# A change to a kernel

A Trainium2 kernel in raw Bass. Each change is traced through the code before it is run; then its result is given, and at the end why.

## The inputs

From the reference program:

~~~python
kernel_name = 'mk_gnn_resnorm_d4_gnn_r32_3d069d'
~~~

The reference program's inputs, by name, type and shape:

~~~text
x: float32 [3125, 96]
src: int32 [103125]
dst: int32 [103125]
edge_type_8: int32 [103125]
L0_gnn_gamma: float32 [11]
L1_gnn_qW: float32 [96, 96]
L1_gnn_kW: float32 [96, 96]
L1_gnn_vW: float32 [96, 96]
L2_gnn_weights: float32 [2, 8, 8, 12, 12]
L2_gnn_loop_w: float32 [2, 96, 96]
L2_gnn_bias: float32 [2, 96]
L3_gnn_W0: float32 [2, 96, 96]
L3_gnn_b0: float32 [2, 96]
L3_gnn_W1: float32 [2, 96, 96]
L3_gnn_b1: float32 [2, 96]
L3_gnn_W2: float32 [2, 192, 96]
L3_gnn_b2: float32 [2, 96]
~~~

## The kernel

This version passes the check below. Parts that the changes do not touch are left out, as marked.

~~~python
import math
from contextlib import ExitStack
import concourse.bass as bass
from concourse import mybir
F32 = mybir.dt.float32
F16 = mybir.dt.float16
BF16 = mybir.dt.bfloat16
I32 = mybir.dt.int32
U16 = mybir.dt.uint16
I16 = mybir.dt.int16
ALU = mybir.AluOpType
ACT = mybir.ActivationFunctionType
AX_X = mybir.AxisListType.X
P = 128
N = 3125
D = 96
NT = -(-N // P)
NP = NT * P
LAST = N - (NT - 1) * P
E = 103125
GCH = 13
NCH = -(-E // (P * GCH)) * GCH
HP = P // 2
NHALF = 2 * NCH
GROW = NCH // GCH
QROW = NHALF // GCH
STEPS = 10
# ... lines 28 to 35 stand in the diff
H = 4
DH = D // H
HW = 32
R = 8
NB = 8
SUB = D // NB
QB = 400
NQB = NP // QB
# ... lines 44 to 50 left out
SLOTS = 3
# ... lines 52 to 54 left out
class Chain:
    def __init__(self, eng, sem):
        self.eng, self.sem, self.n = eng, sem, 0
    def __call__(self, ins):
        self.n += 1
        ins.then_inc(self.sem, 1)
        self.eng.wait_ge(self.sem, self.n)
        return self.n
def gnn_kernel(nc, a, out):
    with ExitStack() as top:
        def new_sb(ctx):
            return lambda name, shape, dt: ctx.enter_context(nc.sbuf_tensor(name, shape, dt))
        in_use = []
        def sem(name):
            in_use.append(nc.alloc_semaphore(name=name))
            return in_use[-1]
# ... lines 71 to 74 left out
        sb = new_sb(top)
# ... lines 76 to 79 left out
        table_dram = nc.dram_tensor("table_dram", [R * NP, 2 * D], F16, kind="Internal").ap()
        x = sb("x", [P, NT, D], F32)
        ident = sb("ident", [P, P], F32)
        NR = 4
        dacc = sb("dacc", [P, NT, NR], F32)
# ... lines 85 to 87 left out
        gather_tab = sb("gather_tab", [1, NT, 2], I32)
        flat = sb("flat", [P, NP], F32)
        HW2 = R * D // 2
        wqk = sb("wqk", [P, 2 * D], F32)
        w_qk = [wqk[0:D, k * D:(k + 1) * D] for k in range(2)]
# ... lines 93 to 95 left out
        qk_scale = sb("scale", [P, 2], F32)
        negs = sb("negs", [P, 1], F32)
        ct_ctx = ExitStack()
        ct = ct_ctx.enter_context(nc.sbuf_tensor("ct", [P, NT, NT, P], F16))
        l0_ctx = ExitStack()
        sb = new_sb(l0_ctx)
# ... lines 102 to 121 stand in the diff
        xone = sb("xone", [1, 1], F32)
        some = wqk[:, 64:64 + NT]
        deg = wqk[:, 89:89 + NT]
        identh = wqk[:, 0:64].bitcast(F16)
        with ExitStack() as ph:
            sb = new_sb(ph)
            s_in = sem("setup_in")
            s_pool = sem("setup_pool")
            s_dve = sem("setup_dve")
            s_pe = sem("setup_pe")
            s_tab = sem("setup_tab")
            words = lambda t, n: ct[0:QROW, t:t + 2, :, :].rearrange("p a s d -> p (a s d)").bitcast(F32)[:, 0:n]
            dst_cm = words(4, GCH * HP).bitcast(I32).rearrange("r (c p) -> r c p", p=HP)
            src_em, dst_em, typ_em = (ct[:, t:t + 1, :, :].rearrange("p a s d -> p (a s d)").bitcast(I32)[:, 0:NCH] for t in (6, 7, 8))
# ... lines 136 to 155 stand in the diff
                    e.dma_start(dst_em[:], a["dst_em"]).then_inc(s_dst, 16)
                    e.dma_start(src_em[:], a["src_em"]).then_inc(s_src, 16)
                    e.dma_start(typ_em, a["typ_em"]).then_inc(s_typ, 16)
                    e.dma_start(dst_cm, a["dst_cm"].rearrange("r c p -> (r c p)").rearrange("(q c p) -> q c p", c=GCH, p=HP)).then_inc(s_in, 16)
                    e.wait_ge(s_in, 16)
                    e.dma_start(x[:], a["x_pt"]).then_inc(s_x_in, 16)
                    e.dma_start(gam[:], a["gamma"].partition_broadcast(P)).then_inc(s_x_in, 16)
                    e.wait_ge(s_edge, 1)
                    e.wait_ge(s_pool, MARGINS)
                    late = NCHP + NCH
                    e.dma_start(edge_col[0:HP, NCHP:late], edge_col[HP:P, 0:NCH]).then_inc(s_shift, 16)
                    e.dma_start(edge_col[HP:P, NCHP:late - 1], edge_col[0:HP, 1:NCH]).then_inc(s_shift, 16)
                    e.dma_start(edge_sv[0:HP, NCHP:late, :].rearrange("p c k -> p (c k)"),
                                edge_sv[HP:P, 0:NCH, :].rearrange("p c k -> p (c k)")).then_inc(s_shift, 16)
                    e.dma_start(edge_sv[HP:P, NCHP:late - 1, :].rearrange("p c k -> p (c k)"),
                                edge_sv[0:HP, 1:NCH, :].rearrange("p c k -> p (c k)")).then_inc(s_shift, 16)
                    e.wait_ge(s_tab, 1)
                    e.dma_start(tile_tab[:], mi[:, :]).then_inc(s_in, 16)
                    e.wait_ge(s_in, 32)
                    e.wait_ge(s_x_in, 32)
                    e.wait_ge(s_shift, 64)
# ... lines 177 to 191 stand in the diff
                                      base=0, pattern=[[-1, P]], channel_multiplier=1))
                    c(e.tensor_copy(identh[:], ident[:]))
                    c(e.memset(padrow[:], 1.0))
                    c(e.affine_select(out=padrow[:], in_=padrow[:], compare_op=ALU.is_ge, fill=0.0,
                                      base=-N, pattern=[[P, NT]], channel_multiplier=1))
                @block.vector
                def _(e):
# ... lines 199 to 209 stand in the diff
                    c(e.tensor_copy(edge_sv[:, 0:NCH, 0], src_em[:]))
                    e.wait_ge(s_typ, 16)
                    e.tensor_scalar(edge_sv[:, 0:NCH, 1].bitcast(I16), typ_em, float(1 << 11), float(15 << 10), ALU.mult, ALU.add).then_inc(s_edge, 1)
                    e.wait_ge(s_in, 16)
# ... lines 214 to 229 stand in the diff
                    e.wait_ge(s_pe, 1)
                    c(e.tensor_reduce(mb[:, 0, :], turned[:, 0, :, 0:QROW], AX_X, ALU.max))
                    e.wait_ge(s_x_in, 32)
                    largest(0)
# ... lines 234 to 256 stand in the diff
                @block.tensor
# ... lines 258 to 265 stand in the diff
            c(e.tensor_scalar(power, bound, 2.0 ** -60, None, ALU.max))
            c(e.tensor_scalar(power.bitcast(I32), power.bitcast(I32), 0x7F800000, None, ALU.bitwise_and))
            c(e.tensor_scalar(scale.bitcast(I32), power.bitcast(I32), -1.0, float((254 + 14) << 23), ALU.mult, ALU.add))
        def load_relations(e, of, s_load):
            for g in range(NB):
                r0 = g * SUB
                for b in range(2):
                    e.dma_start(bd[r0:r0 + SUB, b, 0:HW2].rearrange("i (r c) -> i r c", c=D)[:, :, r0:r0 + SUB],
                                a["weights"][of, b * R // 2:(b + 1) * R // 2, g, :, :].rearrange("r i o -> i r o")).then_inc(s_load, 16)
            e.dma_start(bd[0:D, 0, HW2:], a["loop_w"][of]).then_inc(s_load, 16)
            e.dma_start(bd[D:D + 1, 0, HW2:], a["bias"][of:of + 1, :]).then_inc(s_load, 16)
        LOADS = 2 * NB + 2
        def load(e, ap, least, most):
            return nc.values_load(ap, engines=[e.engine], min_val=least, max_val=most,
# ... lines 280 to 286 stand in the diff
            sb = new_sb(ph)
            s_sel = sem("cnt_sel")
            s_code = sem("cnt_code")
# ... lines 290 to 295 stand in the diff
            s_row_out = sem("cnt_row_out")
            s_ct_out = sem("cnt_ct_out")
            s_stored = [sem(f"cnt_stored{k}") for k in range(2)]
            s_zero = sem("cnt_zero")
            s_prep, s_xt, s_xone, s_xall, s_xread, s_gtab, s_gtab_in = (
# ... lines 301 to 321 stand in the diff
                    e.reg_mov(r, 0)
                return regs
# ... lines 324 to 330 stand in the diff
                        for w in range(WPT):
# ... lines 332 to 354 stand in the diff
                            k = w % 2
                            e.reg_mov(free, past)
                            e.reg_mov(past, n)
# ... lines 358 to 372 stand in the diff
                        ts = PARTS[i]
                        e.wait_ge(s_turn_out, NR * ts.stop + 2)
                        c(e.tensor_reduce(deg[:, ts], dacc[:, ts, :], AX_X, ALU.add))
                        c(e.tensor_scalar(dinv[:, ts], deg[:, ts], 1.0, None, ALU.max))
                        c(e.tensor_scalar(some[:, ts], deg[:, ts], 1.0, None, ALU.min))
                        e.reciprocal(rdeg[:, ts], dinv[:, ts]).then_inc(s_sq, 1)
                    def rows_scaled(i):
# ... lines 380 to 382 left out
                        c(e.scalar_tensor_tensor(val[:, ts, :], x[:, ts, :], scale[:, 0:1],
                                                 dinv[:, ts].unsqueeze(2).to_broadcast([P, ts.stop - ts.start, D]), ALU.mult, ALU.mult))
                    def rows_split(i):
                        ts = PARTS[i]
                        c(e.tensor_copy(u[0][:, ts, 0, :], val[:, ts, :]))
                        c(e.tensor_tensor(u[0][:, ts, 1, :], val[:, ts, :], u[0][:, ts, 0, :], ALU.subtract))
                    with e.Fori(0, NT - 1) as t:
# ... lines 390 to 395 left out
                    e.wait_ge(s_used, e.snap(n) + 1)
# ... lines 397 to 402 left out
                    c(e.tensor_scalar(gc[:, 1:2], gc[:, 1:2], ROUND_UP, None, ALU.add))
                    c(e.tensor_scalar(gc[:, 1:2], gc[:, 1:2], -ROUND_UP, float(SLOTS), ALU.add, ALU.max))
                    c(e.tensor_copy(gi[:, 1:2], gc[:, 1:2]))
                    c(e.tensor_scalar(gc[:, 1:2], gc[:, 1:2], -float(GG), float(NCHG), ALU.mult, ALU.add))
                    c(e.tensor_scalar(gc[:, 0:1], gc[:, 0:1], gc[:, 1:2], None, ALU.min))
                    e.tensor_copy(gi[:, 0:1], gc[:, 0:1]).then_inc(s_gtab, 1)
# ... lines 409 to 414 left out
                def _(e):
                    e.sem_inc(s_used, 1)
                    e.wait_ge(s_zero, 1)
                    n = e.alloc_register("cnt_pe_done")
                    e.reg_mov(n, 0)
                    def window(t, w, groups, first):
                        b, k = w % RING, w % 2
                        before = max(v for v in range(w - WPT, w) if v % WPT % RING == b)
                        if first and w == 2:
                            e.wait_ge(s_xread, 1)
# ... lines 425 to 442 stand in the diff
                            e.wait_ge(s_out, t * WPT + WPT)
                        for s in range(*rounds[q]):
                            mm = e.transpose(turn[q % 2][:, s - rounds[q][0], :],
                                             ct[:, bass.ds(t, 1), s, :].rearrange("p o d -> p (o d)"), identh[:])
                        mm.then_inc(s_turn, 1)
                    def tile(t, first):
                        groups = groups_of(e, t)
                        for w in range(WPT):
                            window(t, w, groups, first)
                            if not first and w in turned_after:
                                turn_round(t - 1, turned_after[w])
                    e.sem_inc(s_turn_out, 2)
                    e.transpose(counts[0:1, 2, 0:P], xpart[:, 5:6], ident[:]).then_inc(s_xt, 1)
                    e.wait_ge(s_xone, 1)
                    e.matmul(codes[:, 2, 0:1], ones[:], xone[:], start=True, stop=True).then_inc(s_xall, 1)
                    tile(0, True)
                    with e.Fori(1, NT) as t:
                        tile(t, False)
                    for q in range(NR):
                        turn_round(NT - 1, q)
                @block.scalar
# ... lines 464 to 486 stand in the diff
                        e.wait_ge(s_turn, t * NR + (q + 1))
                        a0, a1 = rounds[q]
# ... lines 489 to 501 stand in the diff
                    tile(1, False, True)
                    with e.Fori(2, NT - 1) as t:
                        tile(t, False, False)
                    def root(i):
                        e.wait_ge(s_sq, i + 1)
# ... lines 507 to 513 stand in the diff
                            root(1)
                    root(2)
                @block.sync
                def _(e):
                    def tile(t, first):
                        for q in range(NQ):
                            if q == NQ - 1 and not first:
                                row(t - 1)
                            e.wait_ge(s_out, t * WPT + 2 * (q + 1))
                            e.dma_start(code_dram[bass.ds(t, 1), :, q, :, :].rearrange("o p s d -> (o p) (s d)"),
                                        stage[:, q % 2, :, :].rearrange("p s d -> p (s d)")).then_inc(s_stored[q % 2], 16)
                        e.dma_start(ct_dram[bass.ds(t, 1), :, :].rearrange("o p n -> (o p) n"),
                                    ct[:, bass.ds(t, 1), :, :].rearrange("p o s d -> p (o s d)")).then_inc(s_ct_out, 16)
                    def row(t):
                        e.wait_ge(s_turn_out, t * NR + (NR + 2))
                        e.dma_start(c_dram[bass.ds(t, 1), :, :].rearrange("o p n -> (o p) n"), crow).then_inc(s_row_out, 16)
                    tile(0, True)
                    with e.Fori(1, NT) as t:
# ... lines 532 to 538 left out
        def fill_and_load(e_block, name, dest, s_one, clear, load, more=None):
            @e_block.gpsimd
            def _(e):
                for k, tensor in enumerate(clear):
                    e.memset(tensor, 0.0).then_inc(s_one, 1)
                    e.wait_ge(s_one, k + 1)
                e.memset(dest[D:D + 1, :], 1.0).then_inc(s_one, 1)
                e.wait_ge(s_one, len(clear) + 1)
# ... lines 547 to 550 left out
            def _(e):
                if clear:
                    e.wait_ge(s_one, len(clear))
# ... lines 554 to 556 left out
        def norm_and_turn_phase(name, dest, clear, load, more=None):
            G = NT // 5
            tiles = lambda g: slice(5 * g, 5 * g + 5)
            with ExitStack() as ph:
# ... lines 561 to 563 left out
                banks = [ph.enter_context(nc.psum_tensor(f"{name}_bank{k}", [P, 8, P], F32)) for k in range(3)]
                s_dve, s_mean, s_sq, s_var, s_std, s_x, s_mm, s_out, s_one = (
                    sem(f"{name}_{k}") for k in ("dve", "mean", "sq", "var", "std", "x", "mm", "out", "one"))
                with nc.Block() as block:
# ... lines 568 to 588 left out
                    def _(e):
                        for i in range(G + 3):
# ... lines 591 to 601 left out
                            if i >= 3:
                                g = i - 3
                                e.wait_ge(s_mm, g + 1)
                                e.activation(dest[0:D, 5 * g * P:(5 * g + 5) * P],
                                             banks[g % 3][0:D, 0:5, :].rearrange("p a b -> p (a b)"), ACT.Copy).then_inc(s_out, 1)
                    @block.tensor
                    def _(e):
                        for g in range(G):
                            e.wait_ge(s_x, 5 * g + 5)
                            if g >= 3:
                                e.wait_ge(s_out, g - 2)
# ... lines 613 to 615 left out
        with ExitStack() as ph:
# ... lines 617 to 635 left out
            s_code = [sem(f"l0_code{k}") for k in range(2)]
            s_odd, s_fold, s_read, s_any = (sem("l0_" + k) for k in ("odd", "fold", "read", "any"))
            s_mean, s_nsq, s_var, s_std, s_dn, s_xn, s_mm, s_out = (
                sem("ln0_" + k) for k in ("mean", "sq", "var", "std", "dve", "x", "mm", "out"))
            RS = 5
# ... lines 641 to 644 left out
            s_pre, s_pre_in, s_wmax, s_wtop = (sem("pre_" + k) for k in ("zero", "in", "max", "top"))
            sums = [ph.enter_context(nc.psum_tensor(f"sums{k}", [P, 512], F32)) for k in range(RS)]
            turned = ph.enter_context(nc.psum_tensor("ln0_turned", [P, 8, P], F32))
            group = lambda g: slice(5 * g, 5 * g + 5)
            with nc.Block() as block:
                @block.sync
                def _(e):
# ... lines 652 to 656 left out
                    def load_code(t, c, read_before):
                        if read_before is not None:
                            e.wait_ge(s_read, read_before)
                        e.dma_start(code[:, c % 2, :].bitcast(U16), code_dram[bass.ds(t, 1), :, :, :, :].rearrange("o p q s d -> (o p) (q s d)")
                                    ).then_inc(s_code[c % 2], 16)
# ... lines 662 to 673 left out
                def _(e):
                    e.memset(wmax[:], 0.0).then_inc(s_pre, 1)
                    e.wait_ge(s_wmax, 2)
                    e.partition_all_reduce(wtop[:], wmax[:], P, bass.bass_isa.ReduceOp.max).then_inc(s_wtop, 1)
                    e.wait_ge(s_wtop, 1)
                @block.tensor
                def _(e):
                    e.sem_inc(s_u, NT)
                    e.sem_inc(s_free, RS)
                    def turn(g):
                        e.wait_ge(s_xn, 5 * g + 5)
                        if g:
                            e.wait_ge(s_out, g)
# ... lines 687 to 710 left out
                def _(e):
# ... lines 712 to 718 left out
                    def digits(c, k, before):
                        if k == 0:
                            e.wait_ge(s_code[c % 2], before * 8 + 16 * (c // 2 + 1))
# ... lines 722 to 730 left out
                    def any_digit():
# ... lines 732 to 737 left out
                        e.tensor_reduce(three_in[:], odd, AX_X, ALU.max).then_inc(s_any, 1)
# ... lines 739 to 743 left out
                    def tile(n, k, t, par, last):
# ... lines 745 to 747 left out
                        e.tensor_reduce(Sb, sums[t % RS][:, 0:2 * D].rearrange("p (k d) -> p d k", k=2),
                                        AX_X, ALU.add).then_inc(s_s, 1)
# ... lines 750 to 752 left out
                        if not last:
                            e.wait_ge(s_hi, n + 1)
                            e.scalar_tensor_tensor(new[:, t, 1, :], Sb, rdeg[:, t:t + 1], new[:, t, 0, :],
                                                   ALU.mult, ALU.subtract).then_inc(s_u, 1)
# ... lines 757 to 814 left out
                def _(e):
# ... lines 816 to 819 left out
                    def above_three(t, q, before):
                        s0, s1 = PIECE[q]
                        e.wait_ge(s_over, before)
                        e.activation(turned[:, 0:s1 - s0, :], ct[:, bass.ds(t, 1), s0:s1, :].rearrange("p o s d -> p (o s) d"),
                                     ACT.Relu, bias=minus3[:], accum_out=over[:, bass.ds(t, 1), q]).then_inc(s_over, 1)
                    def turned_out(g):
                        e.wait_ge(s_mm, g + 1)
                        e.activation(flat[0:D, 5 * g * P:(5 * g + 5) * P], turned[0:D, 0:5, :].rearrange("p a b -> p (a b)"),
                                     ACT.Copy).then_inc(s_out, 1)
# ... lines 829 to 856 left out
        def transpose_phase(name, source, dest, clear, load, relu=False):
            with ExitStack() as ph:
                s_mm, s_out, s_one = sem(name + "_mm"), sem(name + "_out"), sem(name + "_one")
                banks = [ph.enter_context(nc.psum_tensor(f"{name}_bank{k}", [P, 4, P], F32)) for k in range(4)]
                groups = [(g, min(NT, g + 4)) for g in range(0, NT, 4)]
                with nc.Block() as block:
# ... lines 863 to 872 left out
                    def _(e):
                        for n, (g0, g1) in enumerate(groups):
                            e.wait_ge(s_mm, n + 1)
                            turned = banks[n % 4][0:D, 0:g1 - g0, :].rearrange("p a b -> p (a b)")
# ... lines 877 to 881 left out
        sb = new_sb(rel_ctx)
# ... lines 883 to 888 left out
        with ExitStack() as ph:
# ... lines 890 to 895 left out
            low = [sb(f"low{k}", [D, NP], F16) for k in range(2)]
# ... lines 897 to 923 left out
            with ExitStack() as prep:
# ... lines 925 to 928 left out
                banks = [prep.enter_context(nc.psum_tensor(f"l1_bank{k}", [P, 512], F32)) for k in range(8)]
# ... lines 930 to 989 left out
            with ExitStack() as main:
# ... lines 991 to 1005 left out
                with nc.Block() as block:
# ... lines 1007 to 1028 left out
                    def _(e):
# ... lines 1030 to 1040 left out
                        def sums(b, j):
                            e.wait_ge(s_pr, b * NT + (j + 1 + UR))
                            if j == 0:
                                e.wait_ge(s_acc, b + 1)
                            for h in range(H):
                                mm = e.matmul(acc[h * HW:(h + 1) * HW, 0:QC], v[:, j, h, :], pr[j % UR][:, h, :],
                                              start=(j == 0), stop=(j == NT - 1), skip_group_check=True)
                            mm.then_inc(s_pv, 1)
# ... lines 1049 to 1127 left out
        with ExitStack() as ph:
# ... lines 1129 to 1132 left out
            ones = sb("ones", [2, P], F32)
# ... lines 1134 to 1137 left out
            MR = 4
# ... lines 1139 to 1143 left out
            base = sb("base", [P, NT], F32)
# ... lines 1145 to 1151 left out
            zero = sb("zero", [P, 512], F16)
# ... lines 1153 to 1156 left out
            weight = sb("weight", [P, 1], F32)
# ... lines 1158 to 1162 left out
            src_em, dst_em, typ_em = (scratch[:, k * NCH:(k + 1) * NCH] for k in range(3))
# ... lines 1164 to 1179 left out
            for layer in range(2):
# ... lines 1181 to 1187 left out
                def relation_mask(e, t, r):
                    up = 10 - 2 * r
                    turned = mask[:, r % MR, :, :].rearrange("p s d -> p (s d)").bitcast(I32)
                    words = code[:, t % SLOTS, :, :, :].rearrange("p q s d -> p (q s d)").bitcast(I32)
# ... lines 1192 to 1195 left out
                halves = lambda t, k: tab[:, t, :, k * D:(k + 1) * D].rearrange("p (b r) d -> p b r d", b=2)
# ... lines 1197 to 1203 left out
                s_dve, s_most, s_mt, s_diag, s_mp, s_sc = (sem(nm + k) for k in ("tdve", "most", "most_t", "diag", "most_p", "sc"))
# ... lines 1205 to 1230 left out
                if layer == 0:
                    with ExitStack() as ph:
# ... lines 1233 to 1237 left out
                        bank = ph.enter_context(nc.psum_tensor("ln1_bank", [P, 8, 512], F32))
                        table = [bank[:, 2 * k:2 * k + 2, :] for k in range(3)]
                        att = five(table[2]).rearrange("p (t h c) -> p t h c", h=H, c=HW)
                        turned = five(bank[:, 6:8, :])
# ... lines 1242 to 1244 left out
                        s_att, s_read, s_mean, s_sq, s_var, s_std, s_x, s_one = (
# ... lines 1246 to 1403 left out
                else:
                    with ExitStack() as tb:
                        bank = tb.enter_context(nc.psum_tensor("ht1_bank", [P, 8, 512], F32))
                        table = [bank[:, 2 * k:2 * k + 2, :] for k in range(3)]
                        turned = [five(bank[:, 4:6, :]), five(bank[:, 6:8, :])]
# ... lines 1409 to 1471 left out
                with ExitStack() as ga:
                    s_free, s_acc = (sem(nm + k) for k in ("free", "acc"))
                    s_oh, s_idx, s_g, s_used, s_rest = (sem(nm + k) for k in ("oh", "idx", "g", "used", "rest"))
# ... lines 1475 to 1480 left out
                    bank = ga.enter_context(nc.psum_tensor(nm + "bank", [P, 8, 512], F32))
# ... lines 1482 to 1495 left out
                    def chunk_at(e, first, group):
                        return nc.s_assert_within(e.snap(first + group * GG), 0, NCHG - GG,
                                                  skip_runtime_bounds_check_because="the table's first chunk leaves room for all groups")
# ... lines 1499 to 1502 left out
                    with nc.Block() as block:
# ... lines 1504 to 1511 left out
                        def _(e):
# ... lines 1513 to 1535 left out
                            for g in range(GT):
                                first = first_chunk(e, g)
# ... lines 1538 to 1546 left out
                        def _(e):
# ... lines 1548 to 1560 left out
                            def products(g, k):
                                for j in range(GG):
                                    mm = e.matmul(gacc[g % 2], goh[:, k, j, :], ggot[:, k, j, :], start=(k == 0 and j == 0), stop=False,
                                                  skip_group_check=True)
# ... lines 1565 to 1582 left out
                            def irregular_edges():
                                for b in range(NRB):
                                    e.matmul(rest[:, b, 0:5 * D], zero[:, 0:P], zero[:, 0:5 * D], start=True, stop=False,
                                             skip_group_check=True)
# ... lines 1587 to 1605 left out
                        def _(e):
# ... lines 1607 to 1625 left out
                            past = [counter(e, f"dve_past{k}", 0) for k in range(2)]
# ... lines 1627 to 1631 left out
                            def rest_added(b):
                                for t in range(5 * b, min(TD, 5 * b + 5)):
                                    ins = e.scalar_tensor_tensor(goal[:, t, :], rest[:, b, (t % 5) * D:(t % 5 + 1) * D], rds[:, t:t + 1],
                                                                 goal[:, t, :], ALU.mult, ALU.add)
                                ins.then_inc(s_rest, 1)
                            def one_hots(g, first, at, k, n):
# ... lines 1638 to 1640 left out
                                for j in range(GG):
                                    ins = e.tensor_scalar(goh[:, k, j, :], lane[:], grel[:, k, j:j + 1], 2.0 ** -14,
# ... lines 1643 to 1689 left out
        ct = ct_ctx.enter_context(nc.sbuf_tensor("ct_again", [P, NT, NT, P], F16))
        with ExitStack() as ph:
# ... lines 1692 to 1722 left out
            RS = 3
# ... lines 1724 to 1738 left out
                s_one, s_wt, s_wc, s_wm, s_wo = (sem(nm + k) for k in ("one", "wt", "wc", "wm", "wo"))
# ... lines 1740 to 2106 left out
~~~

## The check

Each version is built for the chip and then run in the instruction-level simulator with its race detector on. The run must end, and the outputs must be finite and agree with the reference within bounds. A version can fail by a data race, a semaphore race, a deadlock, NaN or inf, wrong values, a read of memory that it has not written, or a refusal by the build. The simulator fills memory that was never written with NaN and refuses most reads of bytes that still belong to an earlier tile.

## Change 1, to the kernel above

~~~diff
--- before.py
+++ after.py
@@ -28,8 +28,12 @@
 DW = 16
 WPT = P // DW
 NW = NP // DW
-WC = NT * DW
-GRP = 5
+SW = DW // 2
+WPS = P // SW
+NWS = NP // SW
+WC = NT * SW
+GRP = 3
+PAIR = 2 * GRP
 NCHP = -(-NCH // GRP) * GRP
 DQ = 2 * DW
 NQ = P // DQ
@@ -102,20 +106,21 @@
         gam = sb("gam", [P, STEPS + 1], F32)
         dinv = sb("dinv", [P, NT], F32)
         gi = sb("gi", [NT, 2], I32)
-        onehots = sb("onehots", [P, 2 * GRP * (P + WC)], BF16)
-        u = [onehots[:, 0:NT * 2 * D].bitcast(F16).rearrange("p (t k d) -> p t k d", k=2, d=D)]
+        onehots = sb("onehots", [P, max(2 * PAIR * (P + WC), NT * 2 * D + 4 * D)], F16)
+        u = [onehots[:, 0:NT * 2 * D].rearrange("p (t k d) -> p t k d", k=2, d=D)]
         power = sb("xpower", [P, 1], F32)
         scale = sb("xscale", [P, 2], F32)
         xall = sb("xall", [P, 1], F32)
         edge_ctx = ExitStack()
         sb = new_sb(edge_ctx)
-        tile_tab = sb("tile_tab", [1, NT, WPT + 1], I32)
-        iota = sb("iota", [P, WC], F16)
+        tile_tab = sb("tile_tab", [1, NT, WPS + 1], I32)
+        iota = sb("iota", [P, WC, 2], F16)
         edges = sb("edges", [P, 4 * NCHP], F32)
         edge_col = edges[:, 0:2 * NCHP]
         edge_sv = edges[:, 2 * NCHP:].bitcast(F16).rearrange("p (c k) -> p c k", k=2)
         val = edges[:, 0:NT * D].rearrange("p (t d) -> p t d", d=D)
-        woff = sb("woff", [P, NW], F32)
+        woff = onehots[:, 2 * PAIR * (P + WC):2 * PAIR * (P + WC) + 2 * NWS].bitcast(F32)
+        assert 2 * PAIR * (P + WC) + 2 * NWS <= NT * 2 * D
         gc = sb("gc", [NT, 2], F32)
         ones = sb("ones_row", [1, P], F32)
         xpart = sb("xpart", [P, 6], F32)
@@ -136,20 +141,21 @@
             place = ct[:, 0:2, :, :].rearrange("p a s d -> p (a s d)").bitcast(F32)[:, 0:2 * NCH].rearrange("p (k c) -> p k c", k=2)
             cmm = sb("cmm", [QROW, GCH, 2], F32)
             lent = onehots[:].bitcast(F32)
-            wstart = lent[0:QROW, 0:NW]
+            starts = onehots[0:QROW, 0:NWS]
+            best = lent[0:QROW, NWS // 2:NWS // 2 + 2 * NWS].rearrange("q (k t w) -> q k t w", k=2, w=WPS)
             cfwd = sb("cfwd", [QROW, GCH], F32)
             cbwd = sb("cbwd", [QROW, GCH], F32)
-            hit = words(2, NW * GCH).rearrange("r (w c) -> r w c", c=GCH)
-            best = lent[0:QROW, NW:3 * NW].rearrange("q (k t w) -> q k t w", k=2, w=WPT)
-            mb = sb("mb", [NT, 2, WPT], F32)
-            mc = sb("mc", [NT, WPT + 1], F32)
-            mi = sb("mi", [NT, WPT + 1], I32)
-            low = sb("low", [NT, WPT], F32)
+            hits = ct[0:QROW, 9:13, :, :].rearrange("p a s d -> p (a s d)")[:, 0:2 * GCH * NWS].rearrange("p (k c w) -> p k c w", k=2, w=NWS)
+            by_tile = ct[0:NT, 13, :, :].rearrange("p s d -> p (s d)").bitcast(F32)
+            mb = by_tile[:, 0:2 * WPS].rearrange("p (k w) -> p k w", k=2)
+            mc, mi = by_tile[:, 32:32 + WPS + 1], by_tile[:, 64:64 + WPS + 1].bitcast(I32)
+            low = by_tile[:, 96:96 + WPS]
+            assert 2 * WPS <= 32
             s_edge = sem("setup_edge")
             s_shift = sem("setup_shift")
             s_x_in, s_dst, s_src, s_typ = (sem("setup_" + k) for k in ("x_in", "dst", "src", "typ"))
-            turned = ph.enter_context(nc.psum_tensor("setup_turned", [NT, 2, WPT, P], F32))
-            MARGINS, IDENT, FIRST_HALF = 7, 12, 14
+            turned = ph.enter_context(nc.psum_tensor("setup_turned", [NT, 2, WPS, P], F32))
+            MARGINS, IDENT, FIRST_HALF = 7, 12, [0, 0]
             with nc.Block() as block:
                 @block.sync
                 def _(e):
@@ -177,15 +183,15 @@
                 @block.gpsimd
                 def _(e):
                     c = Chain(e, s_pool)
-                    c(e.iota(wstart[:], [[DW, NW]], base=0, channel_multiplier=0, allow_small_or_imprecise_dtypes=True))
+                    c(e.iota(starts, [[SW, NWS]], base=0, channel_multiplier=0, allow_small_or_imprecise_dtypes=True))
                     c(e.iota(cfwd[:], [[1, GCH]], base=1, channel_multiplier=GCH, allow_small_or_imprecise_dtypes=True))
                     c(e.iota(cbwd[:], [[-1, GCH]], base=NHALF, channel_multiplier=-GCH, allow_small_or_imprecise_dtypes=True))
                     c(e.memset(edge_col[:, NCH:NCHP], -1.0e6))
                     c(e.memset(edge_col[:, NCHP + NCH - 1:], -1.0e6))
                     c(e.memset(edge_sv[:, NCH:NCHP, :], 0.0))
                     c(e.memset(edge_sv[:, NCHP + NCH - 1:, :], 0.0))
-                    c(e.iota(iota[:], [[1, WC]], base=0, channel_multiplier=0, allow_small_or_imprecise_dtypes=True))
-                    c(e.iota(woff[:], [[-WC, NW]], base=0, channel_multiplier=0, allow_small_or_imprecise_dtypes=True))
+                    c(e.iota(iota[:], [[1, WC], [0, 2]], base=0, channel_multiplier=0, allow_small_or_imprecise_dtypes=True))
+                    c(e.iota(woff, [[-WC, NWS]], base=0, channel_multiplier=0, allow_small_or_imprecise_dtypes=True))
                     c(e.memset(ones[:], 1.0))
                     c(e.memset(ident[:], 0.0))
                     c(e.affine_select(out=ident[:], in_=ident[:], compare_op=ALU.not_equal, fill=1.0,
@@ -199,11 +205,11 @@
                     c = Chain(e, s_dve)
                     e.wait_ge(s_dst, 16)
                     c(e.tensor_copy(place[:, 0, :], dst_em[:]))
-                    c(e.tensor_scalar(dst_em[:], dst_em[:], DW.bit_length() - 1, None, ALU.arith_shift_right))
-                    c(e.tensor_scalar(place[:, 1, :], dst_em[:], float(WC - DW), None, ALU.mult))
+                    c(e.tensor_scalar(dst_em[:], dst_em[:], SW.bit_length() - 1, None, ALU.arith_shift_right))
+                    c(e.tensor_scalar(place[:, 1, :], dst_em[:], float(WC - SW), None, ALU.mult))
                     c(e.tensor_tensor(place[:, 0, :], place[:, 0, :], place[:, 1, :], ALU.add))
                     e.wait_ge(s_src, 16)
-                    c(e.tensor_scalar(dst_em[:], src_em[:], 7, DW.bit_length() - 1, ALU.arith_shift_right, ALU.logical_shift_left))
+                    c(e.tensor_scalar(dst_em[:], src_em[:], 7, SW.bit_length() - 1, ALU.arith_shift_right, ALU.logical_shift_left))
                     c(e.tensor_copy(place[:, 1, :], dst_em[:]))
                     c(e.tensor_tensor(edge_col[:, 0:NCH], place[:, 0, :], place[:, 1, :], ALU.add))
                     c(e.tensor_scalar(src_em[:], src_em[:], P - 1, None, ALU.bitwise_and))
@@ -214,16 +220,26 @@
                     c(e.tensor_reduce(cmm[:, :, 0], dst_cm, AX_X, ALU.min))
                     c(e.tensor_reduce(cmm[:, :, 1], dst_cm, AX_X, ALU.max))
                     e.wait_ge(s_pool, 3)
-                    bc = lambda v: v.unsqueeze(1).to_broadcast([QROW, NW, GCH])
-                    bw = lambda v: v.unsqueeze(2).to_broadcast([QROW, NW, GCH])
                     halves = lambda k: best[:, k, :, :].rearrange("p t w -> p (t w)")
-                    c(e.tensor_tensor(hit, bc(cmm[:, :, 1]), bw(wstart[:]), ALU.is_ge))
-                    c(e.tensor_tensor(hit, hit, bc(cbwd[:]), ALU.mult))
-                    c(e.tensor_reduce(halves(0), hit, AX_X, ALU.max))
-                    c(e.tensor_scalar(wstart[:], wstart[:], float(DW), None, ALU.add))
-                    c(e.tensor_tensor(hit, bc(cmm[:, :, 0]), bw(wstart[:]), ALU.is_lt))
-                    c(e.tensor_tensor(hit, hit, bc(cfwd[:]), ALU.mult))
-                    c(e.tensor_reduce(halves(1), hit, AX_X, ALU.max))
+                    c(e.tensor_scalar(cmm[:, :, 0], cmm[:, :, 0], -float(SW), None, ALU.add))
+                    def reached(k, bound, compare, weight):
+                        for at in range(GCH):
+                            ins = e.tensor_scalar(hits[:, k, at, :], starts, bound[:, at:at + 1], weight[:, at:at + 1],
+                                                  compare, ALU.mult)
+                        c(ins)
+                    def most_of(k):
+                        left = GCH
+                        while left > 2:
+                            half = left // 2
+                            c(e.tensor_tensor(hits[:, k, 0:half, :], hits[:, k, 0:half, :], hits[:, k, left - half:left, :], ALU.max))
+                            left -= half
+                        c(e.tensor_tensor(halves(k), hits[:, k, 0, :], hits[:, k, 1, :], ALU.max))
+                    reached(0, cmm[:, :, 1], ALU.is_le, cbwd)
+                    most_of(0)
+                    FIRST_HALF[0] = c.n
+                    reached(1, cmm[:, :, 0], ALU.is_gt, cfwd)
+                    most_of(1)
+                    FIRST_HALF[1] = c.n
                     def largest(g):
                         c(e.tensor_reduce(xpart[:, g:g + 1], x[:, 5 * g:5 * g + 5, :], mybir.AxisListType.XY, ALU.max,
                                           apply_absolute_value=True))
@@ -234,23 +250,23 @@
                     e.wait_ge(s_pe, 2)
                     c(e.tensor_reduce(mb[:, 1, :], turned[:, 1, :, 0:QROW], AX_X, ALU.max))
                     ROUND_UP = 12582912.0
-                    c(e.tensor_scalar(mc[:, 0:WPT], mb[:, 0, :], -1.0, float(NHALF), ALU.mult, ALU.add))
-                    c(e.tensor_scalar(low[:], mc[:, 0:WPT], 0.5, -0.25, ALU.mult, ALU.add))
+                    c(e.tensor_scalar(mc[:, 0:WPS], mb[:, 0, :], -1.0, float(NHALF), ALU.mult, ALU.add))
+                    c(e.tensor_scalar(low[:], mc[:, 0:WPS], 0.5, -0.25, ALU.mult, ALU.add))
                     c(e.tensor_scalar(low[:], low[:], ROUND_UP, -ROUND_UP, ALU.add, ALU.add))
                     c(e.tensor_copy(gc[:, 0:1], low[:, 0:1]))
-                    c(e.tensor_scalar(gc[:, 1:2], mb[:, 1, WPT - 1:WPT], 0.5, 0.25, ALU.mult, ALU.add))
-                    c(e.tensor_tensor(mb[:, 1, :], mb[:, 1, :], mc[:, 0:WPT], ALU.subtract))
-                    c(e.tensor_reduce(mc[:, WPT:WPT + 1], mb[:, 1, :], AX_X, ALU.max))
-                    one = mc[:, WPT:WPT + 1]
+                    c(e.tensor_scalar(gc[:, 1:2], mb[:, 1, WPS - 1:WPS], 0.5, 0.25, ALU.mult, ALU.add))
+                    c(e.tensor_tensor(mb[:, 1, :], mb[:, 1, :], mc[:, 0:WPS], ALU.subtract))
+                    c(e.tensor_reduce(mc[:, WPS:WPS + 1], mb[:, 1, :], AX_X, ALU.max))
+                    one = mc[:, WPS:WPS + 1]
                     c(e.tensor_scalar(one, one, (2 * GRP - 1) / 2, 1.0 / (2 * GRP), ALU.add, ALU.mult))
                     c(e.tensor_scalar(one, one, ROUND_UP, None, ALU.add))
                     c(e.tensor_scalar(one, one, -ROUND_UP, 1.0, ALU.add, ALU.max))
-                    c(e.tensor_copy(mi[:, WPT:WPT + 1], one))
-                    c(e.scalar_tensor_tensor(mc[:, 0:WPT], low[:], -2.0, mc[:, 0:WPT], ALU.mult, ALU.add))
+                    c(e.tensor_copy(mi[:, WPS:WPS + 1], one))
+                    c(e.scalar_tensor_tensor(mc[:, 0:WPS], low[:], -2.0, mc[:, 0:WPS], ALU.mult, ALU.add))
                     c(e.tensor_scalar(one, one, -float(GRP), float(NCHP), ALU.mult, ALU.add))
                     c(e.tensor_scalar(low[:], low[:], one, None, ALU.min))
-                    c(e.scalar_tensor_tensor(mc[:, 0:WPT], mc[:, 0:WPT], float(NCHP), low[:], ALU.mult, ALU.add))
-                    e.tensor_copy(mi[:, 0:WPT], mc[:, 0:WPT]).then_inc(s_tab, 1)
+                    c(e.scalar_tensor_tensor(mc[:, 0:WPS], mc[:, 0:WPS], float(NCHP), low[:], ALU.mult, ALU.add))
+                    e.tensor_copy(mi[:, 0:WPS], mc[:, 0:WPS]).then_inc(s_tab, 1)
                     for g in range(1, NT // 5):
                         largest(g)
                     c(e.tensor_reduce(xpart[:, 5:6], xpart[:, 0:5], AX_X, ALU.max))
@@ -258,8 +274,8 @@
                 def _(e):
                     e.wait_ge(s_pool, IDENT)
                     for k in range(2):
-                        e.wait_ge(s_dve, FIRST_HALF + 4 * k)
-                        for w in range(WPT):
+                        e.wait_ge(s_dve, FIRST_HALF[k])
+                        for w in range(WPS):
                             mm = e.transpose(turned[:, k, w, 0:QROW], best[:, k, :, w], ident[0:QROW, 0:QROW])
                         mm.then_inc(s_pe, 1)
         def power_of_two(c, e, power, bound, scale):
@@ -280,7 +296,7 @@
                                   skip_runtime_bounds_check_because="the tables hold tiles and chunks that exist")
         ROUND = 7
         rounds = [(q, min(NT, q + ROUND)) for q in range(0, NT, ROUND)]
-        assert len(rounds) == NR and WC <= 512 and 2 * NR == WPT
+        assert WC <= 256 and len(rounds) == NR and 2 * WC <= 512 and 2 * NR == WPT and WPS == 2 * WPT
         RING = 3
         turned_after = {1: 0, 3: 1, 4: 2, 6: 3}
         with ExitStack() as ph:
@@ -290,6 +306,7 @@
             s_one = sem("cnt_one")
             s_hot = sem("cnt_hot")
             s_used = sem("cnt_used")
+            s_full = sem("cnt_full")
             s_out = sem("cnt_out")
             s_turn = sem("cnt_turn")
             s_turn_out = sem("cnt_turn_out")
@@ -301,21 +318,23 @@
                 sem("cnt_" + k) for k in ("prep", "xt", "xone", "xall", "xread", "gtab", "gtab_in"))
             PARTS = [slice(0, NT - 2), slice(NT - 2, NT - 1), slice(NT - 1, NT)]
             s_sq, s_sqo = sem("l0_sqrt_in"), sem("l0_sqrt_out")
-            sel = wqk[:, 114:114 + 4 * GRP].rearrange("p (k g c) -> p k g c", k=2, c=2)
-            col = wqk[:, 134:134 + 2 * GRP].rearrange("p (k g) -> p k g", k=2)
+            sel = wqk[:, 114:114 + 2 * PAIR].bitcast(F16).rearrange("p (k c g) -> p k c g", k=2, c=2)
+            col = wqk[:, 134:134 + PAIR].bitcast(BF16).rearrange("p (k g) -> p k g", k=2)
             s_col = sem("cnt_col")
-            codehot = onehots[:, 0:2 * GRP * P].rearrange("p (k g s) -> p k g s", k=2, g=GRP)
+            twos = lambda v: v.rearrange("p (k g s c) -> p k g s c", k=2, g=GRP, c=2)
+            codehot = twos(onehots[:, 0:2 * PAIR * P])
             words = [flat[:, a:b] for a, b in ((0, NP // 2), (NP // 2, NP // 2 + NT * DQ), (NP // 2 + NT * DQ, NP))]
-            srchot = words[2].bitcast(BF16)[:, 0:2 * GRP * P].rearrange("p (k g s) -> p k g s", k=2, g=GRP)
-            hot = onehots[:, 2 * GRP * P:].rearrange("p (k g c) -> p k g c", k=2, g=GRP)
-            zero = sb("cnt_zeros", [P, WC], BF16)
+            srchot = twos(words[2].bitcast(F16)[:, 0:2 * PAIR * P])
+            hot = twos(onehots[:, 2 * PAIR * P:2 * PAIR * (P + WC)])
+            chunk_of = lambda v, k, j: v[:, k, j // 2, :, j % 2]
+            zero = onehots[:, NT * 2 * D:NT * 2 * D + P]
             crow = words[0].bitcast(F16)
             stage = words[1].bitcast(U16).rearrange("p (k s d) -> p k s d", k=2, s=NT)
             counts = ph.enter_context(nc.psum_tensor("counts", [P, RING, 512], F32))
             codes = ph.enter_context(nc.psum_tensor("codes", [P, RING, 512], F32))
             turn = [ph.enter_context(nc.psum_tensor(f"turn{k}", [P, ROUND + 1, P], F16)) for k in range(2)]
             def groups_of(e, t):
-                return load(e, tile_tab[0:1, bass.ds(t, 1), WPT], 1, NCHP // GRP)
+                return load(e, tile_tab[0:1, bass.ds(t, 1), WPS], 1, NCHP // GRP)
             def three(e, name):
                 regs = [e.alloc_register(f"cnt_{name}_{k}") for k in ("done", "past", "free")]
                 for r in regs:
@@ -324,7 +343,7 @@
             with nc.Block() as block:
                 @block.gpsimd
                 def _(e):
-                    e.sem_inc(s_hot, 1)
+                    e.sem_inc(s_code, 1)
                     n, past, free = three(e, "pool")
                     with e.Fori(0, NT) as t:
                         groups = groups_of(e, t)
@@ -332,23 +351,32 @@
                             e.reg_mov(free, past)
                             e.reg_mov(past, n)
                             with e.Fori(0, groups) as g:
-                                first = load(e, tile_tab[0:1, bass.ds(t, 1), w], 0, 2 * NCHP - GRP)
-                                chunk = nc.s_assert_within(e.snap(g * GRP + first), 0, 2 * NCHP - GRP,
-                                                           skip_runtime_bounds_check_because="the table's first chunk leaves room for all groups")
-                                e.wait_ge(s_hot, e.snap(free) + 1)
-                                e.tensor_tensor(col[:, w % 2, :], edge_col[:, bass.ds(chunk, GRP)],
-                                                woff[:, bass.ds(t * WPT + w, 1)].to_broadcast([P, GRP]),
-                                                ALU.add).then_inc(s_col, 1)
-                                e.tensor_copy(sel[:, w % 2, :, :], edge_sv[:, bass.ds(chunk, GRP), :]).then_inc(s_sel, 1)
+                                chunks = []
+                                for h in range(2):
+                                    first = load(e, tile_tab[0:1, bass.ds(t, 1), 2 * w + h], 0, 2 * NCHP - GRP)
+                                    chunks.append(nc.s_assert_within(
+                                        e.snap(g * GRP + first), 0, 2 * NCHP - GRP,
+                                        skip_runtime_bounds_check_because="the table's first chunk leaves room for all groups"))
+                                e.wait_ge(s_code, e.snap(free) + 1)
+                                for h in range(2):
+                                    ins = e.tensor_copy(sel[:, w % 2, :, h * GRP:(h + 1) * GRP],
+                                                        edge_sv[:, bass.ds(chunks[h], GRP), :].rearrange("p g c -> p c g"))
+                                ins.then_inc(s_sel, 1)
+                                for h in range(2):
+                                    ins = e.tensor_tensor(col[:, w % 2, h * GRP:(h + 1) * GRP], edge_col[:, bass.ds(chunks[h], GRP)],
+                                                          woff[:, bass.ds(t * WPS + (2 * w + h), 1)].to_broadcast([P, GRP]), ALU.add)
+                                ins.then_inc(s_col, 1)
                                 e.reg_add(n, n, 1)
                                 e.reg_mov(free, n)
                 @block.vector
                 def _(e):
                     c = Chain(e, s_prep)
-                    e.memset(zero[:], 0.0).then_inc(s_zero, 1)
+                    e.memset(zero, 0.0).then_inc(s_zero, 1)
                     e.wait_ge(s_xt, 1)
                     e.tensor_reduce(xone[:], counts[0:1, 2, 0:P], AX_X, ALU.max).then_inc(s_xone, 1)
                     n, past, free = three(e, "dve")
+                    every = lambda v, m: v.unsqueeze(1).to_broadcast([P, GRP, m, 2])
+                    each = lambda v, m: v.rearrange("p (g c) -> p g c", c=2).unsqueeze(2).to_broadcast([P, GRP, m, 2])
                     def tile(t):
                         groups = groups_of(e, t)
                         for w in range(WPT):
@@ -358,15 +386,14 @@
                             with e.Fori(0, groups):
                                 e.wait_ge(s_used, e.snap(free) + 1)
                                 e.wait_ge(s_sel, e.snap(n) + 1)
-                                for j in range(GRP):
-                                    ins = e.tensor_scalar(codehot[:, k, j, :], iota[:, 0:P], sel[:, k, j, 0:1],
-                                                          sel[:, k, j, 1:2], ALU.is_equal, ALU.mult)
-                                ins.then_inc(s_code, 1)
+                                e.tensor_tensor(srchot[:, k, :, :, :], every(iota[:, 0:P, :], P), each(sel[:, k, 0, :], P),
+                                                ALU.is_equal).then_inc(s_one, 1)
                                 e.wait_ge(s_col, e.snap(n) + 1)
-                                for j in range(GRP):
-                                    ins = e.tensor_scalar(hot[:, k, j, :], iota[:], col[:, k, j:j + 1],
-                                                          None, ALU.is_equal)
-                                ins.then_inc(s_hot, 1)
+                                e.tensor_tensor(hot[:, k, :, :, :], every(iota[:], WC), each(col[:, k, :], WC),
+                                                ALU.is_equal).then_inc(s_hot, 1)
+                                e.wait_ge(s_one, e.snap(n) + 1)
+                                e.tensor_tensor(codehot[:, k, :, :, :], srchot[:, k, :, :, :], each(sel[:, k, 1, :], P),
+                                                ALU.mult).then_inc(s_code, 1)
                                 e.reg_add(n, n, 1)
                                 e.reg_mov(free, n)
                     def degrees(i):
@@ -425,18 +452,21 @@
                         if not first or before >= 0:
                             e.wait_ge(s_out, t * WPT + (before + 1))
                         for bank in (codes, counts):
-                            e.matmul(bank[:, b, 0:WC], zero[:, 0:P], zero[:], start=True, stop=False, skip_group_check=True)
+                            e.matmul(bank[:, b, 0:2], zero, zero[:, 0:2], start=True, stop=False, skip_group_check=True)
                         with e.Fori(0, groups):
-                            e.wait_ge(s_hot, e.snap(n) + 2)
-                            for j in range(GRP):
-                                e.matmul(codes[:, b, 0:WC], codehot[:, k, j, :], hot[:, k, j, :],
+                            e.wait_ge(s_hot, e.snap(n) + 1)
+                            for j in range(PAIR):
+                                h = j // GRP
+                                e.matmul(counts[:, b, h * WC:(h + 1) * WC], chunk_of(srchot, k, j), chunk_of(hot, k, j),
                                          start=False, stop=False, skip_group_check=True)
-                            e.wait_ge(s_one, e.snap(n) + 1)
-                            for j in range(GRP):
-                                mm = e.matmul(counts[:, b, 0:WC], srchot[:, k, j, :], hot[:, k, j, :],
+                            e.wait_ge(s_code, e.snap(n) + 2)
+                            for j in range(PAIR):
+                                h = j // GRP
+                                mm = e.matmul(codes[:, b, h * WC:(h + 1) * WC], chunk_of(codehot, k, j), chunk_of(hot, k, j),
                                               start=False, stop=False, skip_group_check=True)
                             mm.then_inc(s_used, 1)
                             e.reg_add(n, n, 1)
+                        e.matmul(codes[:, b, 0:2], zero, zero[:, 0:2], start=False, stop=True, skip_group_check=True).then_inc(s_full, 1)
                     def turn_round(t, q):
                         e.wait_ge(s_turn_out, t * NR + (q + 1))
                         if q == 0:
@@ -464,23 +494,16 @@
                 def _(e):
                     e.wait_ge(s_xall, 1)
                     e.activation(xall[:], codes[:, 2, 0:1], ACT.Copy).then_inc(s_xread, 1)
-                    n, past = (e.alloc_register(f"cnt_act_{k}") for k in ("done", "past"))
-                    e.reg_mov(n, 0)
-                    def ones(w, groups):
-                        e.reg_mov(past, n)
-                        with e.Fori(0, groups):
-                            e.wait_ge(s_code, e.snap(n) + 1)
-                            e.activation(srchot[:, w % 2, :, :], codehot[:, w % 2, :, :], ACT.Sign).then_inc(s_one, 1)
-                            e.reg_add(n, n, 1)
-                    def window_out(t, w, upto, first):
+                    def window_out(t, w, first):
                         q, h = w // 2, w % 2
                         if h == 0 and (q >= 2 or not first):
                             e.wait_ge(s_stored[q % 2], t * 32 + q // 2 * 16)
-                        e.wait_ge(s_used, e.snap(upto) + 1)
-                        e.activation(ct[:, bass.ds(t, 1), :, w * DW:(w + 1) * DW].rearrange("p o s d -> p (o s) d"),
-                                     counts[:, w % RING, 0:WC].rearrange("p (s d) -> p s d", d=DW), ACT.Copy)
-                        e.activation(stage[:, q % 2, :, h * DW:(h + 1) * DW],
-                                     codes[:, w % RING, 0:WC].rearrange("p (s d) -> p s d", d=DW), ACT.Copy).then_inc(s_out, 1)
+                        e.wait_ge(s_full, t * WPT + (w + 1))
+                        sums = lambda bank: bank[:, w % RING, 0:2 * WC].rearrange("p (h s d) -> p h s d", h=2, d=SW)
+                        e.activation(ct[:, bass.ds(t, 1), :, w * DW:(w + 1) * DW].rearrange("p o s (h d) -> p h (o s) d", h=2),
+                                     sums(counts), ACT.Copy)
+                        e.activation(stage[:, q % 2, :, h * DW:(h + 1) * DW].rearrange("p s (h d) -> p h s d", h=2),
+                                     sums(codes), ACT.Copy).then_inc(s_out, 1)
                     def row_out(t, q, first):
                         if q == 0 and not first:
                             e.wait_ge(s_row_out, t * 16)
@@ -489,13 +512,11 @@
                         e.activation(crow[:, a0 * P:a1 * P], turn[q % 2][:, 0:a1 - a0, :].rearrange("p s d -> p (s d)"),
                                      ACT.Copy, accum_out=dacc[:, bass.ds(t, 1), q]).then_inc(s_turn_out, 1)
                     def tile(t, first, second):
-                        groups = groups_of(e, t)
                         for w in range(WPT):
-                            ones(w, groups)
                             if w:
-                                window_out(t, w - 1, past, first)
+                                window_out(t, w - 1, first)
                             elif not first:
-                                window_out(t - 1, WPT - 1, past, second)
+                                window_out(t - 1, WPT - 1, second)
                             if not first and w - 1 in turned_after:
                                 row_out(t - 1, turned_after[w - 1], second)
                     tile(0, True, False)
@@ -507,7 +528,7 @@
                         e.activation(dinv[:, PARTS[i]], rdeg[:, PARTS[i]], ACT.Sqrt).then_inc(s_sqo, 1)
                     root(0)
                     tile(NT - 1, False, False)
-                    window_out(NT - 1, WPT - 1, n, False)
+                    window_out(NT - 1, WPT - 1, False)
                     for q in range(NR):
                         row_out(NT - 1, q, False)
                         if q == 0:
~~~

### Trace

1. The diff, in order.
 - Constants: SW=8, WPS=16, NWS=400, WC=200, GRP=3, PAIR=6, NCHP=807.
 - Buffers: `onehots` becomes F16 and `u`, `woff` and later `zero` live in it; `tile_tab` is [1,25,17]; `iota` is [P,200,2].
 - Setup scratch: `starts`, `best`, `hits`, `by_tile`; PSUM `turned` doubles; `FIRST_HALF` becomes a list.
 - Setup vector work: per-chunk compares, a max tree, and WPT replaced by WPS in the table arithmetic.
 - Counting: paired layouts, `s_full`, Pool gated on `s_code`, `srchot` built on Vector, two half-windows per bank, and ScalarE only evacuating.

2. `onehots` layout, in F16 elements. The size is max(12*328=3936, 4800+384) = 5184. codehot takes 0..1536, hot 1536..3936 (2*3*200*2=2400), woff 3936..4736 and zero 4800..4928. In setup, `starts` takes 0..400 and `best` words 200..1000, which is 400..2000. Nothing overlaps woff while it is being made. The assert gives 4736 <= 4800. `u` spans 0..4800, so it overwrites woff but not zero.

3. Is woff overwritten by `rows_split` while Pool still needs it? The lines placing that call are partly left out. The printed `e.wait_ge(s_used, e.snap(n) + 1)` follows the loops; a full `s_used` implies every hot, hence every `s_col`, hence every woff read. The last zero matmul comes after the last `s_used`, yet reads only 4800..4928, outside `u`.

4. Setup scratch. `hits` uses ct tiles 9..12: 12800 elements against 2*13*400=10400. `by_tile` uses tile 13 at words 0..32, 32..49, 64..81 and 96..112, all disjoint. Tiles 0,1 (place), 4,5 (dst_cm) and 6..8 (edge arrays) are separate. `starts` reaches 3192 in multiples of 8, exact in F16 (spacing 2 there). The weights reach 1612, also exact.

5. Compares. `starts <= max` times cbwd is the old `max >= wstart`. The minimum is lowered by 8, then `starts > min-8` equals `min < start+8`. `s_pool >= 3` covers starts, cfwd and cbwd. Tree: 13 → 0:6 with 7:13, left 7; 0:3 with 4:7, left 4; 0:2 with 2:4, left 2; then 0 with 1. All 13 chunks enter. Each tree step is chained, and the 13 compares write separate rows with the last one incrementing; the Trainium skill gives VectorE a strict FIFO queue.

6. `FIRST_HALF[k]` is filled in the vector body and read in the tensor body. Could the tensor body see zero? The vector body stands first in the source, so decorators that run in order supply the numbers. Deferred tracing is not shown on the printed lines, and the verdict does not lean on it.

7. `turned`: 2*16*128*4 = 16384 bytes, all eight banks, with no other setup PSUM tensor printed. Half k takes four banks, so Vector's read of half 0 and PE's write of half 1 touch different banks.

8. Table. For x halves the group count is round((x+2.5)/6): x=6 gives 1.417→1, x=7 gives 1.583→2, and x=0 is raised to 1. The start is clamped to 807-3*groups, plus 807 for odd parity; the largest index stays within 2*NCHP-GRP. The margin memsets cover columns 806 and 1612..1613, and MARGINS=7 still counts the first seven Pool operations. IDENT=12 still matches the twelfth.

9. Column arithmetic. The place is (dst>>3)*200 + (dst&7) + (src>>7)*8, at most about 80000, exact in F32. `col` is BF16: 0..199 are exact, and numbers from 256 up cannot round below 256. Negative values stay negative. So out-of-window edges never match, nor do the -1e6 margins. The codes are powers of four up to 2^14, normal in F16. Dropping Sign lets a margin chunk set srchot for source 0, but its hot row is all zero.

10. Views. sel: 12 words → 24 F16 = 2*2*6, at 114..126. col: 6 words → 12 BF16, at 134..140. srchot: 1536 of the 1600 F16 in words[2]. Element j maps to g=j//2, c=j%2 in both `each` and `chunk_of`, and h=j//3 matches Pool's `h * GRP:(h + 1) * GRP`. The tensor_tensor operands have three free dimensions, all SBUF, starting at partition 0, so no quadrant mismatch arises.

11. Pool handshake. Pool adds 1 to `s_code` once. Group 0: the wait for free+1=1 passes; sel, then col are written. Vector waits `s_used >= 1` (PE's initial 1) and `s_sel >= 1`, writes srchot, waits `s_col >= 1`, writes hot, waits `s_one >= 1`, writes codehot; `s_code` becomes 2. PE waits `s_hot >= 1`, then `s_code >= 2`. Second group of the same window: Pool waits `s_code >= 2`, so the last reader of sel is done, and col's reader was issued ahead of it on the FIFO. A new window uses the other k with free=past, the count at the start of the previous window, which covers window w-2.

12. Can two increments satisfy one `s_code` wait? Vector cannot increment before Pool's `s_sel`, which follows Pool's own increment in its stream, so the order is fixed. PE reads srchot under `s_hot`; srchot is issued before hot on Vector and FIFO order covers it. Reuse of srchot, hot and codehot waits on `s_used`, attached to PE's last codes matmul.

13. PSUM accumulation. The start matmul writes only columns 0:2. Does stale data in columns 2..399 survive? The Trainium skill states that the clearing flag covers the whole 2 KiB bank across written quadrants, and a later matmul overwrites where the bit is clear. The first j of each half writes all 200 columns, and groups is at least 1; columns 0:2 add to zero. Then j=1,2 accumulate. 400 columns fit the 512.

14. Evacuation. `s_full` rises once per window: t=0,w=0 gives 1; tile 12,w=3 gives 100; the last gives 200, equal to 24*8+8. PE finishes matmuls in order, so counts is complete too. Ring: window 3 waits for window 0's `s_out`, and window 0 of a later tile for window 6 of the previous one. ScalarE emits window w-1 needing `s_full` and, where h == 0, `s_stored` for stores of earlier windows, so no cycle appears; turn rounds still follow windows 1,3,4,6, and row_out follows window_out of those windows. The (h s d) bank order lands at w*16+h*8+d in ct, and at (w%2)*16+h*8+d in slot q % 2 of stage.

15. Removed ScalarE work took `s_code` and `s_one`; both now have Vector and PE users. Bank 2's start still waits `s_xread`. Space: tile_tab grows 800 bytes, while the separate woff and zero tensors go and onehots shrinks.

16. No fault followed from any step. The riskiest new access is zero/woff inside `onehots` under `u`; zero sits at 4800, beyond `u`, and `e.wait_ge(s_used, e.snap(n) + 1)` covers woff. Residual risk is the unseen register budget for Pool's doubled loads. The forecast is a pass.

Verdict before the run: it passes the check (chance of passing: 78 in 100).

### Result

The version passed the check. It also gave the right result on a Trainium2 chip.

## Why change 1 passed

A near version produced NaN or inf:

~~~text
NonfiniteError: wqk has 64000 nonfinite elements, 41.66666666666667%
~~~

From that version to this one:

~~~diff
--- before.py
+++ after.py
@@ -297,5 +297,5 @@
         ROUND = 7
         rounds = [(q, min(NT, q + ROUND)) for q in range(0, NT, ROUND)]
-        assert len(rounds) == NR and 2 * WC <= 512 and 2 * NR == WPT and WPS == 2 * WPT
+        assert WC <= 256 and len(rounds) == NR and 2 * WC <= 512 and 2 * NR == WPT and WPS == 2 * WPT
         RING = 3
         turned_after = {1: 0, 3: 1, 4: 2, 6: 3}
@@ -320,5 +320,5 @@
             s_sq, s_sqo = sem("l0_sqrt_in"), sem("l0_sqrt_out")
             sel = wqk[:, 114:114 + 2 * PAIR].bitcast(F16).rearrange("p (k c g) -> p k c g", k=2, c=2)
-            col = wqk[:, 134:134 + PAIR].bitcast(F16).rearrange("p (k g) -> p k g", k=2)
+            col = wqk[:, 134:134 + PAIR].bitcast(BF16).rearrange("p (k g) -> p k g", k=2)
             s_col = sem("cnt_col")
             twos = lambda v: v.rearrange("p (k g s c) -> p k g s c", k=2, g=GRP, c=2)
~~~

The riskiest place is the narrowing of `col` to 16 bits. Pool writes it as `edge_col` plus `woff`. By the code, `edge_col` holds window places up to about 80,000 and margins of `-1.0e6`; `woff` falls to -200*399 = -79,800. F16 ends at 65,504. BF16 keeps the exponent range of F32, so `.bitcast(BF16)` leaves every sum finite.

Its coarse mantissa is harmless: integers up to 256 are exact, larger ones cannot round below 256, and negatives stay negative. `iota` only holds 0..199, so `is_equal` matches exactly the right edges; `assert WC <= 256` pins that.

The near version had `.bitcast(F16)`. Its message counts 64000 of 153600 elements of `wqk`; 153600 = 128*3*200*2 is the broadcast read `each(col[:, k, :], WC)`. Divided by 200, 320 of 768 column values were not finite. Likely these are margins: column 806 gives 128, column 1613 gives 128, and the upper half of column 1612 gives 64, in half-windows clamped to both ends. The message does not name the columns.

The trace in hindsight. The forecast was right. Step 9 decided it: it took `col` through BF16 and showed that neither out-of-window edges nor the `-1e6` margins can match 0..199. It never contrasted this with the F16 range, and step 16 named the zero/woff overlay as riskiest instead. Step 15 holds a slip: it gives both `s_code` and `s_one` Vector and PE users, but in the new code only Vector raises and awaits `s_one`, while PE waits on `s_hot` and `s_code`. Nothing in the verdict rests on it. Steps 3 and 6 leaned partly on left-out lines or on the order of tracing; the pass settles both for this build, along with the register budget doubted in step 16.

To carry over. When an operand is narrowed to 16 bits, check the largest magnitude it can carry, sentinels included, against the format's range, and separately check that rounding cannot create a false match in the compare.
